# A change to a kernel

A Trainium2 kernel in Tile for eight cores. Each change is traced through the code before it is run; then its result is given, and at the end why.

## The inputs

From the reference program:

~~~python
kernel_name = 'mk_adaln_ffn_d2_seqx_r4_6f1d1e'
~~~

The reference program's inputs, by name, type and shape, before any split over the cores:

~~~text
x: bfloat16 [8, 256, 512]
cond_2048: bfloat16 [8, 512]
L0_cond_Wq: bfloat16 [256, 256]
L0_cond_Wo: bfloat16 [256, 256]
L0_ffn_w_router: bfloat16 [512, 8]
L0_ffn_w_gate: bfloat16 [8, 512, 352]
L0_ffn_w_up: bfloat16 [8, 512, 352]
L0_ffn_w_down: bfloat16 [8, 352, 512]
L1_cond_W_emb: bfloat16 [512, 1024]
L1_cond_b_emb: bfloat16 [1024]
L1_cond_g_norm: bfloat16 [512]
L1_cond_W_qkv: bfloat16 [512, 1536]
L1_cond_g_q: bfloat16 [32]
L1_cond_g_k: bfloat16 [32]
L1_cond_W_out: bfloat16 [512, 512]
L1_ffn_Wg: bfloat16 [1408, 512]
L1_ffn_Wu: bfloat16 [1408, 512]
L1_ffn_Wd: bfloat16 [512, 1408]
L1_ffn_Wr: bfloat16 [8, 512]
L1_ffn_Ag: bfloat16 [8, 16, 512]
L1_ffn_Bg: bfloat16 [8, 1408, 16]
L1_ffn_Au: bfloat16 [8, 16, 512]
L1_ffn_Bu: bfloat16 [8, 1408, 16]
L1_ffn_Ad: bfloat16 [8, 16, 1408]
L1_ffn_Bd: bfloat16 [8, 512, 16]
~~~

## The kernel

This version passes the check below. Parts that the changes do not touch are left out, as marked.

~~~python
from contextlib import ExitStack
import concourse.bass as bass
from concourse import mybir
from concourse.masks import make_identity
F32 = mybir.dt.float32
F16 = mybir.dt.float16
BF = mybir.dt.bfloat16
U32 = mybir.dt.uint32
AF = mybir.ActivationFunctionType
ALU = mybir.AluOpType
AX = mybir.AxisListType
PSUM = bass.MemoryType.PSUM
E = mybir.EngineType
CT = 320
CE = 96
SCALE = 32.0 ** -0.5
def input_shard_spec():
    return {
        "x": (("core_a", "core_b", "hbm"), None, None),
        "cond_2048": (("core_a", "core_b", "hbm"), None),
    }
def kernel(tc, ins, outs):
    nc = tc.nc
    x, cond = ins["x"], ins["cond_2048"]
    with ExitStack() as root:
        wp = root.enter_context(tc.tile_pool(name="w", bufs=1))
        ap = root.enter_context(tc.tile_pool(name="act", bufs=1))
        moe0 = ExitStack()
        w0 = moe0.enter_context(tc.tile_pool(name="w0", bufs=1))
        load = nc.sync.dma_start
        loadT = nc.sync.dma_start_transpose
        crow4 = wp.tile([4, 128], BF, name="crow4")
        load(crow4[:], cond[0].rearrange("(c p) -> c p", p=128))
        wqT = wp.tile([128, 2, 256], BF, name="wqT")
        nc.scalar.dma_start_transpose(wqT[:], ins["L0_cond_Wq"][:, :])
        x_sb = wp.tile([128, 2, 512], BF, name="x_sb")
        load(x_sb[:], x[0].rearrange("(k p) t -> p k t", p=128))
        nc.scalar.preload_act_table_set("natural_log_exp_and_others")
        woT = wp.tile([128, 2, 256], BF, name="woT")
        loadT(woT[:], ins["L0_cond_Wo"][:, :])
        wr0 = wp.tile([128, 4, 8], BF, name="wr0")
        load(wr0[:], ins["L0_ffn_w_router"].rearrange("(k p) e -> p k e", p=128))
        wg0 = w0.tile([128, 4, 8, 352], BF, name="wg0")
        wu0 = w0.tile([128, 4, 8, 352], BF, name="wu0")
        wd0 = w0.tile([128, 8, 3, 512], BF, name="wd0")
        def load_moe0(wg, wu, wd):
            for eh in range(4):
                for e in range(2 * eh, 2 * eh + 2):
                    load(wg[:, :, e, :], ins["L0_ffn_w_gate"][e].rearrange("(k p) f -> p k f", p=128))
                    load(wu[:, :, e, :], ins["L0_ffn_w_up"][e].rearrange("(k p) f -> p k f", p=128))
                    load(wd[:, e, 0:2, :], ins["L0_ffn_w_down"][e, 0:256].rearrange("(t p) d -> p t d", p=128))
                    load(wd[32:128, e, 2, :], ins["L0_ffn_w_down"][e, 256:352])
        load_moe0(wg0, wu0, wd0)
        rows = wp.tile([14, 128], BF, name="rows")
# ... lines 55 to 58 left out
        bgn = wp.tile([128, 8, 11, 16], BF, name="bgn")
        load(bgn[:], ins["L1_ffn_Bg"].rearrange("e (p j) r -> p e j r", j=11))
        bun = wp.tile([128, 8, 11, 16], BF, name="bun")
        load(bun[:], ins["L1_ffn_Bu"].rearrange("e (p j) r -> p e j r", j=11))
        bdn = wp.tile([128, 8, 4, 16], BF, name="bdn")
        load(bdn[:], ins["L1_ffn_Bd"].rearrange("e (p j) r -> p e j r", j=4))
        wemb = wp.tile([128, 4, 1024], BF, name="wemb")
        load(wemb[:], ins["L1_cond_W_emb"].rearrange("(k p) n -> p k n", p=128))
        wqkv = wp.tile([128, 4, 1536], BF, name="wqkv")
        load(wqkv[:], ins["L1_cond_W_qkv"].rearrange("(k p) n -> p k n", p=128))
        wout = wp.tile([128, 4, 512], BF, name="wout")
        load(wout[:], ins["L1_cond_W_out"].rearrange("(k p) n -> p k n", p=128))
        woutT = wp.tile([128, 4, 512], BF, name="woutT")
        loadT(woutT[:], ins["L1_cond_W_out"][:, :])
        wr1n = wp.tile([8, 512], BF, name="wr1n")
        load(wr1n[:], ins["L1_ffn_Wr"][:, :])
        agT = wp.tile([128, 4, 128], BF, name="agT")
        loadT(agT[:], ins["L1_ffn_Ag"].rearrange("e r d -> (e r) d"))
        auT = wp.tile([128, 4, 128], BF, name="auT")
        loadT(auT[:], ins["L1_ffn_Au"].rearrange("e r d -> (e r) d"))
        wgT = wp.tile([128, 4, 1408], BF, name="wgT")
        loadT(wgT[:], ins["L1_ffn_Wg"][:, :])
        wuT = wp.tile([128, 4, 1408], BF, name="wuT")
        loadT(wuT[:], ins["L1_ffn_Wu"][:, :])
        adT = wp.tile([128, 11, 128], BF, name="adT")
        loadT(adT[:], ins["L1_ffn_Ad"].rearrange("e r f -> (e r) f"))
        wdT = wp.tile([128, 11, 512], BF, name="wdT")
        loadT(wdT[:], ins["L1_ffn_Wd"][:, :])
        def band(t, val, pattern, width, cm):
            nc.gpsimd.memset(t, val)
            nc.gpsimd.affine_select(out=t, in_=t, pattern=pattern, base=0, channel_multiplier=cm,
                                    compare_op=ALU.is_ge, fill=0.0)
            nc.gpsimd.affine_select(out=t, in_=t, pattern=[[-a, n] for a, n in pattern], base=width - 1,
                                    channel_multiplier=-cm, compare_op=ALU.is_ge, fill=0.0)
        ident = wp.tile([128, 128], BF, name="ident")
        make_identity(nc, ident[:])
        ones = wp.tile([128, 128], BF, name="ones")
        nc.gpsimd.memset(ones[:], 1.0)
        upper = wp.tile([128, 128], BF, name="upper")
        nc.gpsimd.affine_select(out=upper[:], in_=ones[:], pattern=[[1, 128]], base=0, channel_multiplier=-1,
                                compare_op=ALU.is_gt, fill=0.0)
        iotaT = wp.tile([128, CT], F16, name="iotaT")
        nc.gpsimd.iota(iotaT[:], pattern=[[1, CT]], base=1, channel_multiplier=0, allow_small_or_imprecise_dtypes=True)
        tiny = wp.tile([128, 1], F32, name="tiny")
        nc.gpsimd.memset(tiny[:], 1e-30)
        c512 = wp.tile([128, 1], BF, name="c512")
        nc.gpsimd.memset(c512[:], 1.0 / 512)
        qn = ap.tile([128, 4, 257], BF, name="qn")
        nc.gpsimd.memset(qn[:, :, 256:257], 1.0)
        iota8 = wp.tile([128, 8], F32, name="iota8")
        nc.gpsimd.iota(iota8[:], pattern=[[1, 8]], base=0, channel_multiplier=0, allow_small_or_imprecise_dtypes=True)
        iotaC = wp.tile([128, CE], F16, name="iotaC")
        nc.gpsimd.iota(iotaC[:], pattern=[[1, CE]], base=1, channel_multiplier=0, allow_small_or_imprecise_dtypes=True)
        hsel = wp.tile([32, 8, 128], BF, name="hsel")
        band(hsel[:], 1.0, [[128, 8], [1, 128]], 32, -32)
        hselT = wp.tile([128, 8, 32], BF, name="hselT")
        band(hselT[:], 1.0 / 32, [[128, 8], [-32, 32]], 32, 1)
        msel = wp.tile([16, 3, 128], BF, name="msel")
        band(msel[:, 0:2, :], 2.0, [[128, 2], [1, 128]], 16, -16)
        nc.gpsimd.tensor_tensor(msel[:, 2, :], msel[:, 1, :], msel[:, 0, :], ALU.subtract)
        eps = wp.tile([128, 1], F32, name="eps")
        nc.gpsimd.memset(eps[:], 1e-6)
        nc.gpsimd.memset(wd0[0:32, :, 2, :], 0.0)
        def top2(ps, sa, pl, pre):
            lg = sa.tile([128, 2, 8], F32, name=pre + "lg")
            nc.vector.tensor_copy(lg[:], pl)
            mx = sa.tile([128, 2, 8], F32, name=pre + "mx")
            ix = sa.tile([128, 2, 8], U32, name=pre + "ix")
            ixf = sa.tile([128, 2, 8], F32, name=pre + "ixf")
            for t in range(2):
                nc.vector.max_with_indices(mx[:, t, :], ix[:, t, :], lg[:, t, :])
            nc.vector.tensor_copy(ixf[:], ix[:])
            oh = sa.tile([128, 2, 4, 8], BF, name=pre + "oh")
            nc.vector.tensor_tensor(oh[:, :, 0:2, :], iota8[:].unsqueeze(1).unsqueeze(1).to_broadcast([128, 2, 2, 8]),
                                    ixf[:, :, 0:2].unsqueeze(3).to_broadcast([128, 2, 2, 8]), ALU.is_equal)
            return lg, mx, oh
        order = ExitStack()
        order.enter_context(tc.manual_schedule(engines={E.PE, E.Activation, E.DVE}))
        zz = wp.tile([128, 512], BF, name="zz")
        nc.vector.memset(zz[:], 0.0)
        def warm(n, dst):
            for _ in range(n):
                nc.tensor.matmul(dst, lhsT=zz[:, 0:128], rhs=zz[:, 0:dst.shape[-1]], start=True, stop=True)
        hn = ap.tile([128, 2, 512], BF, name="hn")
        cols = ap.tile([128, 14], F32, name="cols")
        condT = ap.tile([128, 4], BF, name="condT")
        KS = (128, 128, 65)
        with tc.tile_pool(name="psA", bufs=1, space=PSUM) as ps, tc.tile_pool(name="sA", bufs=1) as sa:
            pwm = ps.tile([128, 512], F32, name="pwm", tag="o", bufs=2)
            warm(8, pwm[:])
            pc = ps.tile([128, 4], BF, name="pc", tag="q", bufs=2)
            nc.tensor.transpose(pc[:], crow4[:], ident[:4, :4])
            nc.vector.tensor_copy(condT[:], pc[:])
            pp = ps.tile([128, 4], F32, name="pp", tag="q", bufs=2)
            nc.tensor.matmul(pp[:], lhsT=upper[:], rhs=condT[:], start=True, stop=False)
            for i in range(1, 4):
                nc.tensor.matmul(pp[:, i:4], lhsT=ones[:], rhs=condT[:, 0:4 - i], start=False, stop=(i == 3))
            pos = sa.tile([128, 4], F32, name="pos")
            nc.vector.scalar_tensor_tensor(pos[:], pp[:], 1.0, condT[:], ALU.add, ALU.mult)
            sel = sa.tile([128, 4, CT + 1], BF, name="sel")
            for i in range(4):
                p = ps.tile([128, 256], F32, name="pqn", tag="o", bufs=2)
                for k in range(2):
                    nc.tensor.matmul(p[:], lhsT=x_sb[:, k, i * 128:(i + 1) * 128], rhs=wqT[:, k, :],
                                     start=(k == 0), stop=(k == 1))
                nc.scalar.copy(qn[:, i, 0:256], p[:])
                nc.vector.tensor_scalar(sel[:, i, 0:CT], iotaT[:], pos[:, i:i + 1], None, ALU.is_equal)
            nc.vector.tensor_scalar(sel[:, :, CT:CT + 1], condT[:].unsqueeze(2), -1.0, 1.0, ALU.mult, ALU.add)
            qcT = sa.tile([128, 2, CT], BF, name="qcT")
            v0 = sa.tile([128, 3, 256], BF, name="v0")
            used = sa.tile([128, 3, 32], BF, name="used")
            ctxT = sa.tile([128, 2, CT + 1], BF, name="ctxT")
            selT = sa.tile([128, 3, 512], BF, name="selT")
            wrc = sa.tile([128, 2, 3, 8], BF, name="wrc")
            es = {}
            def compact(m):
                p = ps.tile([128, CT], F32, name="pqc", tag="q", bufs=2)
                for i in range(4):
                    nc.tensor.matmul(p[:], lhsT=qn[:, i, m * 128:(m + 1) * 128], rhs=sel[:, i, 0:CT],
                                     start=(i == 0), stop=(i == 3))
                nc.vector.tensor_copy(qcT[:, m, :], p[:])
            def score(g, what, wn=3):
                s2 = ps.tile([128, 2, 512], F32, name="s2", tag="s2", bufs=2)
                if what == "t":
                    for r in range(4):
                        nc.tensor.matmul(s2[64 * (r // 2):64 * (r // 2) + 64, r % 2, 0:CT],
                                         lhsT=qcT[32 * r:32 * r + 32, g, 256:CT], rhs=qcT[32 * r:32 * r + 32, g, :],
                                         start=True, stop=True)
                else:
                    pr, j = what
# ... lines 189 to 194 left out
                e = es[g, what] = sa.tile([128, 2, CT], BF, name="e", tag="e", bufs=10)
                nc.scalar.activation(e[:], s2[:, :, 0:CT], AF.Exp, scale=SCALE)
            def values(k):
                p = ps.tile([128, 257], F32, name="pvc", tag="q", bufs=2)
                for h0, n in (((0, 128),) if k < 2 else ((0, 64), (64, 64))):
                    for i in range(4):
                        nc.tensor.matmul(p[h0:h0 + n, :], lhsT=sel[:, i, k * 128:k * 128 + n], rhs=qn[:, i, :],
                                         start=(i == 0), stop=(i == 3))
                nc.vector.tensor_copy(v0[:, k, :], p[:, 0:256])
                nc.vector.tensor_copy(used[:, k, :], p[:, 256:257].to_broadcast([128, 32]))
            acc = {}
            def pv(g, part):
                if part == 0:
                    acc[g] = [ps.tile([128, CT], F32, name="pctx", tag="o", bufs=2), ps.tile([128, CT], F32, name="pden", tag="o", bufs=2)]
# ... lines 209 to 222 left out
            def norm(g):
                rd = sa.tile([128, CT], F32, name="rd", tag="rd", bufs=2)
                nc.scalar.activation(rd[:], acc[g][1][:], AF.Ln, bias=tiny[:], scale=1.0)
                nc.scalar.activation(rd[:], rd[:], AF.Exp, scale=-1.0)
                nc.vector.tensor_tensor(ctxT[:, g, 0:CT], acc[g][0][:], rd[:], ALU.mult)
            def selt(k):
                p = ps.tile([128, 512], BF, name="pst", tag="q", bufs=2)
                for i in range(4):
                    nc.tensor.transpose(p[0:KS[k], i * 128:(i + 1) * 128], sel[:, i, k * 128:k * 128 + KS[k]], ident[:])
                nc.vector.tensor_copy(selT[0:KS[k], k, :], p[0:KS[k], :])
# ... lines 233 to 251 left out
            pm = ps.tile([128, 2], F32, name="pm", tag="q", bufs=2)
# ... lines 253 to 261 left out
            pwr = ps.tile([128, 3, 8], F32, name="pwr", tag="q", bufs=2)
# ... lines 263 to 269 left out
            pha = ps.tile([128, 2, 512], F32, name="pha", tag="s2", bufs=2)
            phb = ps.tile([128, 2, 512], F32, name="phb", tag="s2", bufs=2)
            ph = (pha[:, 0, 0:256], phb[:, 0, 0:256], pha[0:65, 1, 0:256])
            def wo(m):
                for k in range(3):
                    nc.tensor.matmul(ph[k], lhsT=ctxT[:, m, k * 128:k * 128 + KS[k]], rhs=woT[:, m, :], start=(m == 0), stop=(m == 1))
            wo(0)
            norm(1)
            ph0 = ps.tile([128, 512], F32, name="phn", tag="q", bufs=2)
            warm(5, ph0[:])
            wo(1)
            outc = sa.tile([128, 3, 256], BF, name="outc")
# ... lines 282 to 284 left out
            pl = ps.tile([128, 2, 8], F32, name="pl", tag="o", bufs=2)
            for t in range(2):
                for k in range(3):
                    for z in range(2):
                        nc.tensor.matmul(pl[:, t, :], lhsT=outc[0:KS[k], k, t * 128:(t + 1) * 128], rhs=wrc[0:KS[k], z, k, :],
                                         start=(k == 0 and z == 0), stop=(k == 2 and z == 1))
            mx = ap.tile([128, 2, 8], F32, name="mx0")
            msk = ap.tile([128, 2, 8], BF, name="msk")
            for t in range(2):
                nc.vector.max(mx[:, t, :], pl[:, t, :])
            nc.vector.tensor_tensor(msk[:], pl[:], mx[:, :, 1:2].to_broadcast([128, 2, 8]), ALU.is_ge)
            pp = ps.tile([128, 2, 8], F32, name="pp0", tag="o", bufs=2)
            for t in range(2):
                p = ph0 if t == 0 else ps.tile([128, 512], F32, name="phn", tag="q", bufs=2)
                for k in range(3):
                    nc.tensor.matmul(p[:], lhsT=outc[0:KS[k], k, t * 128:(t + 1) * 128], rhs=selT[0:KS[k], k, :], start=(k == 0), stop=(k == 2))
                if t == 0:
                    nc.tensor.matmul(pp[:], lhsT=upper[:], rhs=msk[:], start=True, stop=False)
                    nc.tensor.matmul(pp[:, 1, :], lhsT=ones[:], rhs=msk[:, 0, :], start=False, stop=True)
                nc.scalar.copy(hn[:, t, :], p[:])
            pos = ap.tile([128, 2, 8], F32, name="pos0")
            nc.vector.scalar_tensor_tensor(pos[:], pp[:], 1.0, msk[:], ALU.add, ALU.mult)
            nm0 = ap.tile([128, 2], F32, name="nm0")
            nc.gpsimd.tensor_scalar(nm0[:], mx[:, :, 0], -1.0, None, ALU.mult)
            ex0 = ap.tile([128, 2, 8], F32, name="ex0")
            for t in range(2):
                nc.scalar.activation(ex0[:, t, :], pl[:, t, :], AF.Exp, bias=nm0[:, t:t + 1])
            nc.scalar.preload_act_table_set("silu_and_others")
            nc.gpsimd.tensor_tensor(ex0[:], ex0[:], msk[:], ALU.mult)
        x1 = ap.tile([128, 2, 512], F32, name="x1")
        bgT = ap.tile([128, 1408], BF, name="bgT")
        buT = ap.tile([128, 1408], BF, name="buT")
        bdT = ap.tile([128, 512], BF, name="bdT")
        wr1 = ap.tile([128, 4, 8], BF, name="wr1")
        wry = ap.tile([128, 2, 4, 8], BF, name="wry")
        ss = ap.tile([128, 8], F32, name="ss")
        gs = ap.tile([128, 4], F32, name="gs")
        rstd = ap.tile([128, 2], F32, name="rstd")
        xr = ap.tile([128, 2, 512], BF, name="xr")
        with tc.tile_pool(name="psB", bufs=1, space=PSUM, reuse_waits="tile") as ps, \
                tc.tile_pool(name="sB", bufs=1, reuse_waits="tile") as sa:
            sel = sa.tile([128, 2, 8, CE], BF, name="sel0")
            xg = sa.tile([128, 8, 4, CE], BF, name="xg")
            def mksel(e):
                for t in range(2):
                    eng = nc.gpsimd if (t == 1 and e >= 4) else nc.vector
                    eng.tensor_scalar(sel[:, t, e, :], iotaC[:], pos[:, t, e:e + 1], None, ALU.is_equal)
            def gather(e):
                p = ps.tile([128, 4, CE], F32, name="pg", tag="y", bufs=2)
                if e == 0:
                    warm(3, p[:].rearrange("p k s -> p (k s)"))
                for k in range(4):
                    for t in range(2):
                        nc.tensor.matmul(p[:, k, :], lhsT=hn[:, t, k * 128:(k + 1) * 128], rhs=sel[:, t, e, :],
                                         start=(t == 0), stop=(t == 1))
                if e % 2:
                    nc.scalar.copy(xg[:, e], p[:])
                else:
                    nc.vector.tensor_copy(xg[:, e], p[:])
            F0 = (0, 128, 224)
            hs = {}
            def gateup(e):
                gu = ps.tile([128, 2, 512], F32, name="gu", tag="gu", bufs=2)
                for c, wt in enumerate((wg0, wu0)):
                    for f in range(3):
                        for k in range(4):
                            nc.tensor.matmul(gu[:, c, f * CE:(f + 1) * CE], lhsT=wt[:, k, e, F0[f]:F0[f] + 128],
                                             rhs=xg[:, e, k, :], start=(k == 0), stop=(k == 3))
                sg = sa.tile([128, 3 * CE], BF, name="sg", tag="sg", bufs=2)
                nc.scalar.activation(sg[:], gu[:, 0, 0:3 * CE], AF.Silu)
                hs[e] = sa.tile([128, 3, CE], BF, name="hh", tag="hh", bufs=3)
                nc.vector.tensor_tensor(hs[e][:].rearrange("p f s -> p (f s)"), sg[:], gu[:, 1, 0:3 * CE], ALU.mult)
            ys = {}
            def down0(e):
                p = ps.tile([CE, 512], F32, name="py0", tag="y", bufs=2)
                for f in range(3):
                    nc.tensor.matmul(p[:], lhsT=hs[e][:, f, :], rhs=wd0[:, e, f, :], start=(f == 0), stop=(f == 2))
                ys[e] = sa.tile([CE, 512], BF, name="y0", tag="y0", bufs=3)
                nc.scalar.activation(ys[e][:], p[:], AF.Copy, scale=csl[:, e:e + 1])
            po = [ps.tile([128, 512], F32, name=f"po{t}", tag=f"po{t}") for t in range(2)]
            def combine(e):
                for t in range(2):
                    nc.tensor.matmul(po[t][:], lhsT=selT[:, t, e, :], rhs=ys[e][:], start=False, stop=(e == 7))
            chunks = []
            for src, dst, n in ((bgn, bgT, 11), (bun, buT, 11), (bdn, bdT, 4)):
                src2 = sa.tile([128, n, 8, 16], BF, name="src2", tag="src2", bufs=3)
                nc.gpsimd.tensor_copy(src2[:], src[:].rearrange("p e j r -> p j e r"))
                chunks += [(src2, dst, n, j0) for j0 in range(0, n, 4)]
            def lorat(i):
                src2, dst, n, j0 = chunks[i]
                dv = dst[:].rearrange("q (p j) -> q j p", j=n)
                jn = min(4, n - j0)
                p = ps.tile([128, 4, 128], BF, name="pbt", tag="y", bufs=2)
                for j in range(jn):
                    nc.tensor.transpose(p[:, j, :], src2[:, j0 + j].rearrange("p e r -> p (e r)"), ident[:])
                nc.vector.tensor_copy(dv[:, j0:j0 + jn, :], p[:, 0:jn, :])
            mksel(0)
            mksel(1)
            gather(0)
            mksel(2)
# ... lines 385 to 390 left out
            coef = sa.tile([128, 2, 8], BF, name="coef")
            sc0 = sa.tile([128, 2], F32, name="sc0")
            nc.vector.tensor_reduce(sc0[:], ex0[:], AX.X, ALU.add)
            nc.vector.reciprocal(sc0[:], sc0[:])
            nc.vector.tensor_tensor(coef[:], ex0[:], sc0[:].unsqueeze(2).to_broadcast([128, 2, 8]), ALU.mult)
            gateup(1)
            gather(3)
            pcs = ps.tile([CE, 8], F32, name="pcs", tag="y", bufs=2)
            for e in range(8):
                for t in range(2):
                    nc.tensor.matmul(pcs[:, e:e + 1], lhsT=sel[:, t, e, :], rhs=coef[:, t, e:e + 1], start=(t == 0), stop=(t == 1))
            csl = sa.tile([CE, 8], F32, name="csl")
            nc.vector.tensor_copy(csl[:], pcs[:])
# ... lines 404 to 406 left out
            selT = sa.tile([CE, 2, 8, 128], BF, name="selT0")
            for t in range(2):
                p = ps.tile([CE, 8, 128], BF, name="pst0", tag="y", bufs=2)
                for e in range(8):
                    nc.tensor.transpose(p[:, e, :], sel[:, t, e, :], ident[:])
                if t == 0:
                    nc.scalar.copy(selT[:, t], p[:])
                else:
                    nc.vector.tensor_copy(selT[:, t], p[:])
            down0(1)
            for t in range(2):
                nc.tensor.matmul(po[t][:], lhsT=ident[:], rhs=x_sb[:, t, :], start=True, stop=False)
            for e in range(3, 8):
                gateup(e)
                if e + 2 < 8:
                    gather(e + 2)
                combine(e - 3)
                down0(e - 1)
                lorat(e - 3)
            combine(5)
            pss = ps.tile([128, 8], F32, name="pss", tag="gu", bufs=2)
            for c in range(8):
                for k in range(4):
                    nc.tensor.matmul(pss[:, c:c + 1], lhsT=wemb[:, k, c * 128:(c + 1) * 128], rhs=condT[:, k:k + 1],
                                     start=(k == 0), stop=(k == 3))
            pw = ps.tile([128, 4, 8], BF, name="pw", tag="gu", bufs=2)
            for k in range(4):
                nc.tensor.transpose(pw[:, k, :], wr1n[:, k * 128:(k + 1) * 128], ident[:8, :8])
            nc.vector.tensor_copy(wr1[:], pw[:])
            pr_ = ps.tile([128, 14], BF, name="pr", tag="gu", bufs=2)
            nc.tensor.transpose(pr_[:], rows[:], ident[:14, :14])
            nc.vector.tensor_copy(cols[:], pr_[:])
            nc.vector.tensor_tensor(ss[:], pss[:], cols[:, 0:8], ALU.add)
            nc.vector.scalar_tensor_tensor(gs[:], ss[:, 0:4], 1.0, cols[:, 8:12], ALU.add, ALU.mult)
            down0(7)
            nc.scalar.preload_act_table_set("natural_log_exp_and_others")
            combine(6)
            lorat(5)
            pwy = ps.tile([128, 4, 8], F32, name="pwy", tag="gu", bufs=2)
# ... lines 446 to 449 left out
            wry32 = sa.tile([128, 4, 8], F32, name="wry32")
            nc.vector.tensor_tensor(wry32[:], pwy[:], wr1[:], ALU.add)
            nc.vector.tensor_copy(wry[:, 0], wry32[:])
            nc.vector.tensor_tensor(wry[:, 1], wry32[:], wry[:, 0], ALU.subtract)
            combine(7)
            lorat(6)
            pwm = ps.tile([128, 512], F32, name="pwm1", tag="gu", bufs=2)
            warm(10, pwm[:])
            junk = sa.tile([128, 2, 512], BF, name="junk")
            sq = sa.tile([128, 2], F32, name="sq")
            lr = sa.tile([128, 2], F32, name="lr")
            for t in range(2):
                nc.scalar.activation(junk[:, t, :], po[t][:], AF.Square, accum_out=sq[:, t:t + 1])
                nc.scalar.activation(lr[:, t:t + 1], sq[:, t:t + 1], AF.Ln, bias=eps[:], scale=1.0 / 512)
                nc.scalar.activation(rstd[:, t:t + 1], lr[:, t:t + 1], AF.Exp, scale=-0.5)
                nc.vector.tensor_scalar(xr[:, t, :], po[t][:], rstd[:, t:t + 1], None, ALU.mult)
            for t in range(2):
                nc.scalar.copy(x1[:, t, :], po[t][:])
        moe0.close()
        yT = ap.tile([128, 4, 256], BF, name="yT")
        oT = ap.tile([128, 4, 256], BF, name="oT")
        oTl = ap.tile([128, 4, 256], BF, name="oTl")
        with tc.tile_pool(name="psC", bufs=1, space=PSUM, reuse_waits="tile") as ps, \
                tc.tile_pool(name="sC", bufs=1, reuse_waits="tile") as sa:
            px = [ps.tile([128, 2, 256], BF, name=f"px{z}", tag="o", bufs=2) for z in range(2)]
            for t in range(2):
                for k in range(4):
                    nc.tensor.transpose(px[k // 2][:, k % 2, t * 128:(t + 1) * 128], xr[:, t, k * 128:(k + 1) * 128], ident[:])
            xnT = sa.tile([128, 4, 256], BF, name="xnT")
            for k in (0, 2, 1, 3):
                src = px[k // 2][:, k % 2, :]
                if k // 2:
                    nc.scalar.activation(xnT[:, k, :], src, AF.Identity, bias=ss[:, 4 + k:5 + k], scale=gs[:, k:k + 1])
                else:
                    nc.vector.tensor_scalar(xnT[:, k, :], src, gs[:, k:k + 1], ss[:, 4 + k:5 + k], ALU.mult, ALU.add)
            qg = sa.tile([128, 4, 2, 256], F32, name="qg")
            qk = sa.tile([128, 4, 2, 256], BF, name="qk")
            sqk = sa.tile([128, 4, 2, 256], BF, name="sqk")
            v1 = sa.tile([128, 2, 512], BF, name="v1")
            pms = ps.tile([32, 256], F32, name="pms", tag="o", bufs=2)
            def meansq(hb):
                for c in range(2):
                    nc.tensor.matmul(pms[:], lhsT=hselT[:, 2 * hb + c, :], rhs=sqk[:, hb, c, :],
                                     start=(hb == 0 and c == 0), stop=(hb == 3 and c == 1))
            def vproj(t):
                p = ps.tile([128, 512], F32, name="pv1", tag="pq", bufs=2)
                for k in range(4):
                    nc.tensor.matmul(p[:], lhsT=xnT[:, k, t * 128:(t + 1) * 128], rhs=wqkv[:, k, 1024:1536],
                                     start=(k == 0), stop=(k == 3))
                nc.vector.tensor_copy(v1[:, t, :], p[:])
            for hb in range(4):
                p = ps.tile([128, 2, 256], F32, name="pqk", tag="pq", bufs=2)
# ... lines 502 to 516 left out
            rl = sa.tile([32, 256], F32, name="rl")
            ri = sa.tile([32, 256], F32, name="ri")
            rh = sa.tile([32, 2, 256], BF, name="rh")
# ... lines 520 to 524 left out
            def normqk(hb):
                pb = ps.tile([128, 2, 256], F32, name="pb", tag="pq", bufs=2)
                if hb == 0:
                    warm(3, pb[:].rearrange("p a b -> p (a b)"))
                for c in range(2):
                    for z in range(2):
                        nc.tensor.matmul(pb[:, c, :], lhsT=hsel[:, 2 * hb + c, :], rhs=rh[:, z, :],
                                         start=(z == 0), stop=(z == 1))
                nc.vector.tensor_tensor(qk[:, hb], pb[:], qg[:, hb], ALU.mult)
            def score1(pair):
                hb, r0 = pair // 2, 2 * (pair % 2)
                s2 = ps.tile([128, 2, 2, 256], F32, name="s21", tag="s2", bufs=2)
                for j in range(2):
                    for r in range(2):
                        b = 32 * (r0 + r)
                        nc.tensor.matmul(s2[:, r, j, :], lhsT=qk[b:b + 32, hb, 1, j * 128:(j + 1) * 128],
                                         rhs=qk[b:b + 32, hb, 0, :], start=True, stop=True)
                e1[pair] = sa.tile([128, 2, 2, 256], BF, name="e1", tag="e1", bufs=4)
                nc.scalar.activation(e1[pair][:], s2[:], AF.Exp, scale=SCALE)
            def pv1(hb):
                pctx = pc1[:, hb % 2, :]
                pden = ps.tile([128, 256], F32, name="pden1", tag="pq", bufs=2)
                for p, w in ((pden[:], 1), (pctx, 0)):
                    for j in range(2):
                        for r in range(4):
                            h = 4 * hb + r
                            lw = ones[:, 0:32] if w else v1[:, j, 32 * h:32 * h + 32]
                            nc.tensor.matmul(p[32 * r:32 * r + 32], lhsT=lw, rhs=e1[2 * hb + r // 2][:, r % 2, j, :],
                                             start=(j == 0), stop=(j == 1), skip_group_check=True, tile_position=(0, 32 * r))
                rd = sa.tile([128, 256], F32, name="rd1", tag="rd1", bufs=2)
                if hb < 3:
                    nc.vector.reciprocal(rd[:], pden[:])
                else:
                    nc.scalar.activation(rd[:], pden[:], AF.Ln)
                    nc.scalar.activation(rd[:], rd[:], AF.Exp, scale=-1.0)
                o32 = sa.tile([128, 256], F32, name="o32", tag="o32", bufs=2)
                nc.vector.tensor_tensor(o32[:], pctx, rd[:], ALU.mult)
                if hb < 3:
                    nc.gpsimd.tensor_copy(oT[:, hb, :], o32[:])
                else:
                    nc.scalar.copy(oT[:, hb, :], o32[:])
                eng = nc.gpsimd if hb < 3 else nc.vector
                eng.tensor_tensor(oTl[:, hb, :], o32[:], oT[:, hb, :], ALU.subtract)
            normqk(0)
            normqk(1)
# ... lines 570 to 573 left out
            pc1 = ps.tile([128, 2, 256], F32, name="pc1", tag="o", bufs=2)
            pwm = ps.tile([128, 512], F32, name="pwm2", tag="o", bufs=2)
# ... lines 576 to 580 left out
                if pair % 2:
                    pv1(pair // 2)
            warm(6, pwm[:])
        with tc.tile_pool(name="sD", bufs=1, reuse_waits="tile") as sa, tc.tile_pool(name="psD", bufs=1, space=PSUM, reuse_waits="tile") as ps:
            mine = [[sa.tile([128, 256], BF, name=f"mine{t}{c}") for c in range(2)] for t in range(2)]
            ab = sa.tile([128, 2, 256], BF, name="ab0")
            ab1 = sa.tile([128, 2, 256], BF, name="ab1")
            mk = sa.tile([128, 2, 256], F32, name="mk")
            gus, hbs = {}, sa.tile([128, 11, 256], BF, name="hbs")
            hss = {}
            pd = ps.tile([128, 2, 256], F32, name="pd", tag="pd")
            def base(f):
                fs = slice(f * 128, (f + 1) * 128)
                gu = gus[f] = ps.tile([128, 2, 256], F32, name="gu1", tag="gu", bufs=5)
                for c, wt in enumerate((wgT, wuT)):
                    for k in range(4):
                        nc.tensor.matmul(gu[:, c, :], lhsT=wt[:, k, fs], rhs=yT[:, k, :],
                                         start=(c == 0 and k == 0), stop=(k == 3), skip_group_check=True)
            def lora(f, v):
                fs = slice(f * 128, (f + 1) * 128)
                a = ab if v == 1 else ab1
                for c, wt in enumerate((bgT, buT)):
                    nc.tensor.matmul(gus[f][:, c, :], lhsT=wt[:, fs], rhs=a[:, c, :], start=False, stop=True, skip_group_check=True)
            def act(f, v):
                sg = sa.tile([128, 256], BF, name="sg1", tag="sg", bufs=6)
                nc.scalar.activation(sg[:], gus[f][:, 0, :], AF.Silu)
                if v:
                    hss[f, v] = sa.tile([128, 256], BF, name="hh1", tag="hh", bufs=6)
                    dst = hss[f, v][:]
                else:
                    dst = hbs[:, f, :]
                nc.vector.tensor_tensor(dst, sg[:], gus[f][:, 1, :], ALU.mult)
            def down(f, v):
                nc.tensor.matmul(pd[:, v - 1, :], lhsT=adT[:, f, :], rhs=hss[f, v][:],
                                 start=(f == 0 and v == 1), stop=(f == 10), skip_group_check=True)
            pl = ps.tile([128, 2, 8], F32, name="pl1", tag="t", bufs=2)
# ... lines 617 to 623 left out
            py = [ps.tile([128, 2, 256], F32, name=f"py{m2}", tag="gu", bufs=5) for m2 in range(2)]
            def yproj(m):
                for k in range(4):
                    nc.tensor.matmul(py[m // 2][:, m % 2, :], lhsT=wout[:, k, m * 128:(m + 1) * 128], rhs=oT[:, k, :],
                                     start=(k == 0), stop=(k == 3 and m >= 2))
                if m < 2:
                    nc.tensor.matmul(py[0][:, m, :], lhsT=ident[:], rhs=oT[:, m, :], start=False, stop=True)
# ... lines 631 to 634 left out
            pt = ps.tile([16, 256], BF, name="pt1", tag="t", bufs=2)
# ... lines 636 to 639 left out
            ohT = sa.tile([16, 256], BF, name="ohT")
            nc.vector.tensor_copy(ohT[:], pt[:])
            nm = sa.tile([128, 2], F32, name="nm")
            nc.gpsimd.tensor_scalar(nm[:], mx[:, :, 0], -1.0, None, ALU.mult)
            ex = sa.tile([128, 2, 8], F32, name="ex")
            sm = sa.tile([128, 2], F32, name="sm")
# ... lines 646 to 649 left out
            N = 11
            pk = ps.tile([128, 2, 256], F32, name="pk", tag="t", bufs=2)
            for c in range(2):
                nc.tensor.matmul(pk[:, c, :], lhsT=msel[:, 2 * c, :], rhs=ohT[:], start=True, stop=True)
            pa = ps.tile([128, 2, 256], F32, name="pa", tag="t", bufs=2)
# ... lines 655 to 657 left out
            pas = sa.tile([128, 2, 256], F32, name="pas")
# ... lines 659 to 661 left out
            def weights():
                nc.vector.reciprocal(sm[:], sm[:])
                wts = sa.tile([128, 2, 2], F32, name="wts")
# ... lines 665 to 667 left out
                pt = ps.tile([16, 256], BF, name="pt2", tag="t", bufs=2)
                for t in range(2):
                    nc.tensor.transpose(pt[:, t * 128:(t + 1) * 128], oh[:, t, 2:4, :].rearrange("p c e -> p (c e)"), ident[:])
                owT = sa.tile([16, 256], BF, name="owT")
                nc.vector.tensor_copy(owT[:], pt[:])
                yield
                pk = ps.tile([128, 2, 256], F32, name="pk2", tag="t", bufs=2)
# ... lines 675 to 685 left out
            if True:
# ... lines 687 to 705 left out
                dm = sa.tile([128, 2, 256], F32, name="dm")
                nc.vector.tensor_tensor(dm[:], pd[:], mk[:], ALU.mult)
                dms = sa.tile([128, 256], BF, name="dms")
                nc.vector.tensor_tensor(dms[:], dm[:, 0, :], dm[:, 1, :], ALU.add)
                for c in range(2):
                    for t in range(2):
                        cs = slice(c * 256, (c + 1) * 256)
                        ts = slice(t * 128, (t + 1) * 128)
                        po = ps.tile([128, 256], F32, name="pf", tag="t", bufs=2)
# ... lines 715 to 719 left out
            every = [[sa.tile([128, 8, 256], BF, name=f"every{t}{c}") for c in range(2)] for t in range(2)]
# ... lines 721 to 730 left out
~~~

## The check

Each version is built for the chip and then run in the instruction-level simulator with its race detector on. The run must end, and the outputs must be finite and agree with the reference within bounds. A version can fail by a data race, a semaphore race, a deadlock, NaN or inf, wrong values, a read of memory that it has not written, or a refusal by the build. The simulator fills memory that was never written with NaN and refuses most reads of bytes that still belong to an earlier tile. Tile gives a tile its slot at its first write; tiles of one tag take their slots in the order in which the code first writes them, while other ready work may be reordered; a deadlock over slots is found when the kernel is built.

## Change 1, to the kernel above

~~~diff
--- before.py
+++ after.py
@@ -14,6 +14,7 @@
 CT = 320
 CE = 96
 SCALE = 32.0 ** -0.5
+LIMITS = (-1.0, float(CT), float(CE), 2.0, (78.0 * SCALE) ** 2)
 def input_shard_spec():
     return {
         "x": (("core_a", "core_b", "hbm"), None, None),
@@ -134,6 +135,9 @@
             return lg, mx, oh
         order = ExitStack()
         order.enter_context(tc.manual_schedule(engines={E.PE, E.Activation, E.DVE}))
+        lim = wp.tile([128, 5], F32, name="lim")
+        for c, v in enumerate(LIMITS):
+            nc.gpsimd.memset(lim[:, c:c + 1], v)
         zz = wp.tile([128, 512], BF, name="zz")
         nc.vector.memset(zz[:], 0.0)
         def warm(n, dst):
@@ -153,7 +157,7 @@
             nc.tensor.matmul(pp[:], lhsT=upper[:], rhs=condT[:], start=True, stop=False)
             for i in range(1, 4):
                 nc.tensor.matmul(pp[:, i:4], lhsT=ones[:], rhs=condT[:, 0:4 - i], start=False, stop=(i == 3))
-            pos = sa.tile([128, 4], F32, name="pos")
+            pos = posA = ap.tile([128, 4], F32, name="pos")
             nc.vector.scalar_tensor_tensor(pos[:], pp[:], 1.0, condT[:], ALU.add, ALU.mult)
             sel = sa.tile([128, 4, CT + 1], BF, name="sel")
             for i in range(4):
@@ -312,6 +316,7 @@
             nc.scalar.preload_act_table_set("silu_and_others")
             nc.gpsimd.tensor_tensor(ex0[:], ex0[:], msk[:], ALU.mult)
         x1 = ap.tile([128, 2, 512], F32, name="x1")
+        flag = ap.tile([1, 1], mybir.dt.int32, name="flag")
         bgT = ap.tile([128, 1408], BF, name="bgT")
         buT = ap.tile([128, 1408], BF, name="buT")
         bdT = ap.tile([128, 512], BF, name="bdT")
@@ -378,6 +383,18 @@
                 for j in range(jn):
                     nc.tensor.transpose(p[:, j, :], src2[:, j0 + j].rearrange("p e r -> p (e r)"), ident[:])
                 nc.vector.tensor_copy(dv[:, j0:j0 + jn, :], p[:, 0:jn, :])
+            sq0 = sa.tile([128, 4, 256], BF, name="sq0")
+            nc.gpsimd.tensor_tensor(sq0[:], qn[:, :, 0:256], qn[:, :, 0:256], ALU.mult)
+            big = sa.tile([128, 5], F32, name="big")
+            def bounds():
+                qs = sa.tile([128, 32], F32, name="qs")
+                nc.vector.tensor_reduce(qs[:], sq0[:].rearrange("p i (h d) -> p (i h) d", d=32), AX.X, ALU.add)
+                nc.vector.tensor_reduce(big[:, 0:1], qs[:], AX.X, ALU.max)
+                nc.vector.tensor_reduce(big[:, 1:2], posA[:], AX.X, ALU.max)
+                nc.vector.tensor_reduce(big[:, 2:3], pos[:].rearrange("p t e -> p (t e)"), AX.X, ALU.max)
+                two = sa.tile([128, 2], F32, name="two")
+                nc.vector.tensor_reduce(two[:], msk[:], AX.X, ALU.add)
+                nc.vector.tensor_reduce(big[:, 3:4], two[:], AX.X, ALU.max)
             mksel(0)
             mksel(1)
             gather(0)
@@ -423,6 +440,8 @@
                 combine(e - 3)
                 down0(e - 1)
                 lorat(e - 3)
+                if e == 5:
+                    bounds()
             combine(5)
             pss = ps.tile([128, 8], F32, name="pss", tag="gu", bufs=2)
             for c in range(8):
@@ -438,6 +457,11 @@
             nc.vector.tensor_copy(cols[:], pr_[:])
             nc.vector.tensor_tensor(ss[:], pss[:], cols[:, 0:8], ALU.add)
             nc.vector.scalar_tensor_tensor(gs[:], ss[:, 0:4], 1.0, cols[:, 8:12], ALU.add, ALU.mult)
+            gg = sa.tile([128, 1], F32, name="gg")
+            nc.gpsimd.tensor_tensor(gg[:], cols[:, 12:13], cols[:, 13:14], ALU.mult)
+            nc.gpsimd.tensor_tensor(big[:, 4:5], gg[:], gg[:], ALU.mult)
+            over = sa.tile([128, 5], BF, name="over")
+            nc.vector.tensor_tensor(over[:], big[:], lim[:], ALU.is_gt)
             down0(7)
             nc.scalar.preload_act_table_set("natural_log_exp_and_others")
             combine(6)
@@ -451,6 +475,11 @@
             nc.vector.tensor_tensor(wry32[:], pwy[:], wr1[:], ALU.add)
             nc.vector.tensor_copy(wry[:, 0], wry32[:])
             nc.vector.tensor_tensor(wry[:, 1], wry32[:], wry[:, 0], ALU.subtract)
+            pfl = ps.tile([1, 5], F32, name="pfl", tag="gu", bufs=2)
+            nc.tensor.matmul(pfl[:], lhsT=ones[:, 0:1], rhs=over[:], start=True, stop=True)
+            nfl = sa.tile([1, 1], F32, name="nfl")
+            nc.vector.tensor_reduce(nfl[:], pfl[:], AX.X, ALU.add)
+            nc.vector.tensor_scalar(flag[:], nfl[:], 0.5, None, ALU.is_gt)
             combine(7)
             lorat(6)
             pwm = ps.tile([128, 512], F32, name="pwm1", tag="gu", bufs=2)
@@ -581,6 +610,158 @@
                 if pair % 2:
                     pv1(pair // 2)
             warm(6, pwm[:])
+        order.close()
+        bad = nc.values_load(flag[:], min_val=0, max_val=1)
+        with tc.If(bad != 0):
+            with tc.tile_pool(name="sS", bufs=1, reuse_waits="tile") as sa, tc.tile_pool(name="psS", bufs=1, space=PSUM, reuse_waits="tile") as ps:
+                def softmax_pv(s, n, rowmask, uniform, values, dst_of):
+                    m = sa.tile([128, 1], F32, name="sm_m", tag="sm_m", bufs=2)
+                    nc.vector.tensor_reduce(m[:], s, AX.X, ALU.max)
+                    nc.vector.tensor_scalar(m[:], m[:], -SCALE, None, ALU.mult)
+                    e = sa.tile([128, n], F32, name="sm_e", tag="sm_e", bufs=2)
+                    d = sa.tile([128, 1], F32, name="sm_d", tag="sm_d", bufs=2)
+                    nc.scalar.activation(e[:], s, AF.Exp, bias=m[:], scale=SCALE, accum_out=d[:])
+                    nc.vector.reciprocal(d[:], d[:])
+                    pr = sa.tile([128, n], BF, name="sm_p", tag="sm_p", bufs=2)
+                    if rowmask is not None:
+                        nc.vector.tensor_tensor(d[:], d[:], rowmask, ALU.mult)
+                        nc.vector.tensor_scalar(pr[:], e[:], d[:], uniform, ALU.mult, ALU.add)
+                    else:
+                        nc.vector.tensor_scalar(pr[:], e[:], d[:], None, ALU.mult)
+                    pt = ps.tile([128, n], BF, name="sm_pt", tag="pt", bufs=2)
+                    for k in range(n // 128):
+                        nc.tensor.transpose(pt[:, k * 128:(k + 1) * 128], pr[:, k * 128:(k + 1) * 128], ident[:])
+                    pts = sa.tile([128, n], BF, name="sm_pts", tag="sm_pts", bufs=2)
+                    nc.vector.tensor_copy(pts[:], pt[:])
+                    o = ps.tile([128, 128], F32, name="sm_o", tag="o", bufs=2)
+                    b = dst_of
+                    for k in range(n // 128):
+                        nc.tensor.matmul(o[b:b + 32, :], lhsT=values(k), rhs=pts[:, k * 128:(k + 1) * 128],
+                                         start=(k == 0), stop=(k == n // 128 - 1), tile_position=(0, b))
+                    return o[b:b + 32, :]
+                qT = sa.tile([128, 2, 512], BF, name="s_qT")
+                for m in range(2):
+                    p = ps.tile([128, 512], F32, name="s_p", tag="p", bufs=2)
+                    for k in range(2):
+                        nc.tensor.matmul(p[:], lhsT=wqT[:, k, m * 128:(m + 1) * 128], rhs=x_sb[:, k, :], start=(k == 0), stop=(k == 1))
+                    nc.vector.tensor_copy(qT[:, m, :], p[:])
+                neg = sa.tile([1, 512], BF, name="s_neg")
+                nc.sync.dma_start(neg[:], cond[:, :])
+                nc.vector.tensor_scalar(neg[:], neg[:], -1.0, 1e30, ALU.add, ALU.mult)
+                row = sa.tile([128, 4], F32, name="s_row")
+                nc.vector.tensor_copy(row[:], condT[:])
+                uni = sa.tile([128, 4], F32, name="s_uni")
+                nc.vector.tensor_scalar(uni[:], row[:], -1.0 / 512, 1.0 / 512, ALU.mult, ALU.add)
+                cT = sa.tile([128, 2, 512], BF, name="s_cT")
+                for h in range(8):
+                    b = 32 * (h % 4)
+                    for i in range(4):
+                        s = ps.tile([128, 512], F32, name="s_s", tag="p", bufs=2)
+                        nc.tensor.matmul(s[:], lhsT=qT[b:b + 32, h // 4, i * 128:(i + 1) * 128], rhs=qT[b:b + 32, h // 4, :], start=True, stop=False)
+                        nc.tensor.matmul(s[:], lhsT=ones[0:1, :], rhs=neg[:], start=False, stop=True)
+                        o = softmax_pv(s[:], 512, row[:, i:i + 1], uni[:, i:i + 1], lambda k, h=h: qn[:, k, 32 * h:32 * h + 32], b)
+                        nc.vector.tensor_copy(cT[b:b + 32, h // 4, i * 128:(i + 1) * 128], o)
+                hT = sa.tile([128, 4, 256], BF, name="s_hT")
+                for t in range(4):
+                    p = ps.tile([128, 256], F32, name="s_ph", tag="p", bufs=2)
+                    for k in range(2):
+                        nc.tensor.matmul(p[:], lhsT=cT[:, k, t * 128:(t + 1) * 128], rhs=woT[:, k, :], start=(k == 0), stop=(k == 1))
+                    nc.vector.tensor_copy(hT[:, t, :], p[:])
+                pl = ps.tile([128, 2, 8], F32, name="s_pl", tag="p", bufs=2)
+                for t in range(2):
+                    for k in range(4):
+                        nc.tensor.matmul(pl[:, t, :], lhsT=hT[:, k, t * 128:(t + 1) * 128], rhs=wr0[:, k, :], start=(k == 0), stop=(k == 3))
+                lg, mx, oh = top2(ps, sa, pl[:], "s0")
+                ed = sa.tile([128, 2], F32, name="s_ed")
+                nc.vector.tensor_tensor(ed[:], mx[:, :, 1], mx[:, :, 0], ALU.subtract)
+                nc.scalar.activation(ed[:], ed[:], AF.Exp)
+                w = sa.tile([128, 2, 2], F32, name="s_w")
+                nc.vector.tensor_scalar(w[:, :, 0], ed[:], 1.0, None, ALU.add)
+                nc.vector.reciprocal(w[:, :, 0], w[:, :, 0])
+                nc.vector.tensor_tensor(w[:, :, 1], ed[:], w[:, :, 0], ALU.mult)
+                ohw = sa.tile([128, 2, 2, 8], F32, name="s_ohw")
+                nc.vector.tensor_tensor(ohw[:], oh[:, :, 0:2, :], w[:].unsqueeze(3).to_broadcast([128, 2, 2, 8]), ALU.mult)
+                coef = sa.tile([128, 2, 8], F32, name="s_coef")
+                nc.vector.tensor_tensor(coef[:], ohw[:, :, 0], ohw[:, :, 1], ALU.add)
+                nc.vector.tensor_copy(x1[:], x_sb[:])
+                wd = sa.tile([128, 3, 512], BF, name="s_wd")
+                nc.vector.memset(wd[0:32, 2, :], 0.0)
+                for e in range(8):
+                    wgu = sa.tile([128, 2, 4, 352], BF, name="s_wgu")
+                    nc.sync.dma_start(wgu[:, 0], ins["L0_ffn_w_gate"][e].rearrange("(k p) f -> p k f", p=128))
+                    nc.sync.dma_start(wgu[:, 1], ins["L0_ffn_w_up"][e].rearrange("(k p) f -> p k f", p=128))
+                    nc.sync.dma_start(wd[:, 0:2, :], ins["L0_ffn_w_down"][e, 0:256].rearrange("(t p) d -> p t d", p=128))
+                    nc.sync.dma_start(wd[32:128, 2, :], ins["L0_ffn_w_down"][e, 256:352])
+                    hh = sa.tile([128, 3, 256], BF, name="s_hh")
+                    for f, f0 in enumerate((0, 128, 224)):
+                        gu = ps.tile([128, 2, 256], F32, name="s_gu", tag="p", bufs=2)
+                        for c in range(2):
+                            for k in range(4):
+                                nc.tensor.matmul(gu[:, c, :], lhsT=wgu[:, c, k, f0:f0 + 128], rhs=hT[:, k, :], start=(k == 0), stop=(k == 3))
+                        g = sa.tile([128, 256], F32, name="s_g", tag="s_g")
+                        nc.vector.tensor_copy(g[:], gu[:, 0, :])
+                        ex = sa.tile([128, 256], F32, name="s_ex", tag="s_ex")
+                        nc.vector.scalar_tensor_tensor(ex[:], g[:], -1.0, g[:], ALU.mult, ALU.min)
+                        nc.scalar.activation(ex[:], ex[:], AF.Exp)
+                        nu = sa.tile([128, 256], F32, name="s_nu", tag="s_nu")
+                        nc.vector.tensor_scalar(nu[:], g[:], 0.0, None, ALU.is_ge)
+                        nc.vector.tensor_tensor(nu[:], nu[:], ex[:], ALU.max)
+                        nc.vector.tensor_scalar(ex[:], ex[:], 1.0, None, ALU.add)
+                        nc.vector.reciprocal(ex[:], ex[:])
+                        nc.vector.tensor_tensor(nu[:], nu[:], ex[:], ALU.mult)
+                        nc.vector.tensor_tensor(nu[:], nu[:], g[:], ALU.mult)
+                        nc.vector.tensor_tensor(hh[:, f, :], nu[:], gu[:, 1, :], ALU.mult)
+                    for t in range(2):
+                        p = ps.tile([128, 512], F32, name="s_py", tag="p", bufs=2)
+                        for f in range(3):
+                            nc.tensor.matmul(p[:], lhsT=hh[:, f, t * 128:(t + 1) * 128], rhs=wd[:, f, :], start=(f == 0), stop=(f == 2))
+                        nc.vector.scalar_tensor_tensor(x1[:, t, :], p[:], coef[:, t, e:e + 1], x1[:, t, :], ALU.mult, ALU.add)
+                xs = sa.tile([128, 2, 512], BF, name="s_xs")
+                xT = sa.tile([128, 4, 256], BF, name="s_xT")
+                jk = sa.tile([128, 512], F32, name="s_jk")
+                st = sa.tile([128, 2], F32, name="s_st")
+                for t in range(2):
+                    nc.scalar.activation(jk[:], x1[:, t, :], AF.Square, accum_out=st[:, t:t + 1])
+                    nc.scalar.activation(st[:, t:t + 1], st[:, t:t + 1], AF.Ln, bias=eps[:], scale=1.0 / 512)
+                    nc.scalar.activation(st[:, t:t + 1], st[:, t:t + 1], AF.Exp, scale=-0.5)
+                    nc.vector.tensor_scalar(xs[:, t, :], x1[:, t, :], st[:, t:t + 1], None, ALU.mult)
+                for k in range(4):
+                    p = ps.tile([128, 256], BF, name="s_px", tag="pt", bufs=2)
+                    for t in range(2):
+                        nc.tensor.transpose(p[:, t * 128:(t + 1) * 128], xs[:, t, k * 128:(k + 1) * 128], ident[:])
+                    nc.vector.tensor_scalar(xT[:, k, :], p[:], gs[:, k:k + 1], ss[:, 4 + k:5 + k], ALU.mult, ALU.add)
+                qkT = sa.tile([128, 2, 4, 256], BF, name="s_qkT")
+                v1 = sa.tile([128, 2, 512], BF, name="s_v1")
+                for t in range(2):
+                    for c in range(3):
+                        p = ps.tile([128, 512], F32, name="s_pq", tag="p", bufs=2)
+                        for k in range(4):
+                            nc.tensor.matmul(p[:], lhsT=xT[:, k, t * 128:(t + 1) * 128], rhs=wqkv[:, k, c * 512:(c + 1) * 512], start=(k == 0), stop=(k == 3))
+                        if c == 2:
+                            nc.vector.tensor_copy(v1[:, t, :], p[:])
+                            continue
+                        nc.scalar.activation(jk[:], p[:], AF.Square)
+                        hs = sa.tile([128, 16], F32, name="s_hs", tag="s_hs", bufs=2)
+                        nc.vector.tensor_reduce(hs[:], jk[:].rearrange("p (h d) -> p h d", d=32), AX.X, ALU.add)
+                        nc.scalar.activation(hs[:], hs[:], AF.Ln, bias=eps[:], scale=1.0 / 32)
+                        nc.scalar.activation(hs[:], hs[:], AF.Exp, scale=-0.5)
+                        qh = sa.tile([128, 512], BF, name="s_qh", tag="s_qh", bufs=2)
+                        nc.vector.tensor_tensor(qh[:].rearrange("p (h d) -> p h d", d=32), p[:].rearrange("p (h d) -> p h d", d=32),
+                                                hs[:].unsqueeze(2).to_broadcast([128, 16, 32]), ALU.mult)
+                        for hb in range(4):
+                            pt = ps.tile([128, 128], BF, name="s_pt", tag="pt", bufs=2)
+                            nc.tensor.transpose(pt[:], qh[:, hb * 128:(hb + 1) * 128], ident[:])
+                            nc.vector.tensor_scalar(qkT[:, c, hb, t * 128:(t + 1) * 128], pt[:], cols[:, 12 + c:13 + c], None, ALU.mult)
+                for h in range(16):
+                    b, hb = 32 * (h % 4), h // 4
+                    for i in range(2):
+                        isl = slice(i * 128, (i + 1) * 128)
+                        s = ps.tile([128, 256], F32, name="s_s1", tag="p", bufs=2)
+                        nc.tensor.matmul(s[:], lhsT=qkT[b:b + 32, 0, hb, isl], rhs=qkT[b:b + 32, 1, hb, :], start=True, stop=True)
+                        o = softmax_pv(s[:], 256, None, None, lambda k, h=h: v1[:, k, 32 * h:32 * h + 32], b)
+                        nc.vector.tensor_copy(oT[b:b + 32, hb, isl], o)
+                        nc.vector.tensor_tensor(oTl[b:b + 32, hb, isl], o, oT[b:b + 32, hb, isl], ALU.subtract)
+        order.enter_context(tc.manual_schedule(engines={E.PE, E.Activation, E.DVE}))
         with tc.tile_pool(name="sD", bufs=1, reuse_waits="tile") as sa, tc.tile_pool(name="psD", bufs=1, space=PSUM, reuse_waits="tile") as ps:
             mine = [[sa.tile([128, 256], BF, name=f"mine{t}{c}") for c in range(2)] for t in range(2)]
             ab = sa.tile([128, 2, 256], BF, name="ab0")
~~~

### Trace

1. The hunks, in order:
   - `LIMITS` is a constant of five floats.
   - `lim` [128,5] F32 in `wp`, filled by five Pool memsets.
   - `pos` of stage A moves to pool `ap`, also named `posA`.
   - `flag` [1,1] int32 in `ap`.
   - `sq0`, `big`, `bounds()` in `sB`; `bounds()` is called at e == 5.
   - `gg`, `big[:, 4:5]` and `over`.
   - `pfl`, PSUM tag "gu", then `nfl` and `flag`.
   - `order.close()`, `values_load`, and a `tc.If` body with pools `sS` and `psS` (tags "pt", "o", "p", two slots each) that rewrites `x1`, `oT`, `oTl`. Then `manual_schedule` is entered again.

2. Is the branch taken at all? `LIMITS[0]` is -1.0. `big[:, 0:1]` is the max over `qs`, which are sums of squares from `sq0`, so it is at least 0. `over[:, 0]` is then 1 on all 128 partitions, `pfl[0,0]` is 128, `nfl` is at least 128, and `flag` is 1 on any finite input. Every run executes the fallback, so all of it counts.

3. Are all bytes behind `flag` written? Columns 0 to 3 of `big` come from `bounds()`, column 4 from the Pool product. `lim` gets columns 0 to 4. `posA` is written by the `scalar_tensor_tensor` in stage A, and inside `bounds()` the name `pos` is the later `pos0` tile [128,2,8]. `qn[:, :, 0:256]` is written for i = 0..3. Pool operands here are all SBUF. All written.

4. Can tag "gu" lock with the extra `pfl`? First writes run pss, pw, pr, pwy, pfl, pwm1 over two slots. `pw` is freed by the copy to `wr1`, so `pr` takes that slot. The copy to `cols` frees `pr`, and the `ss` add frees `pss`. `pwy` and `pfl` need one slot each, and `pfl`'s operand `over` depends on `cols` and Pool work only. `pwm1` follows once `pwy` or `pfl` is read, and those DVE readers stand before it. No cycle.

5. Does `sB` still fit? Printed bytes per partition:
   - `wp` about 85,700, `w0` 69,632, `ap` about 17,450 (23,600 with yT, oT, oTl).
   - `sB` about 30,000.
   - Together about 208,900 at the larger `ap`; growth about 2,260 (sq0 2,048, qs 128, small ones), giving about 211,150 against about 212,800.

   The left-out lines may add a little, so this is narrow but not shown to fail. By the time `sS` opens, `moe0` has returned 69,632 bytes, ample for its roughly 45 KB. `psS` takes six banks, with `psC` closed and `psD` not open.

6. The fallback's score matmuls, for head h and query block i:
   `nc.tensor.matmul(s[:], lhsT=qT[b:b + 32, ...], rhs=qT[b:b + 32, ...], start=True, stop=False)`
   `nc.tensor.matmul(s[:], lhsT=ones[0:1, :], rhs=neg[:], start=False, stop=True)`.
   `s` is [128,512] F32, exactly one bank, all four quadrants. For h = 0, b = 0: the first uses rows 0 to 31, the second row 0, the same row tile. For h = 1, b = 32: the first occupies row group 32 to 63, the second row group 0. For h = 7, b = 96: row group 96 against row group 0.

7. Is the pair ordered when the row tiles differ? Both are TensorE instructions, so no semaphore is put between them; they have queue order only. The Trainium skill's PSUM page says different row tiles may not access one PSUM bank at the same time, that software must synchronise them, and that two such writes of one tiling mode into one bank × quadrant raise the collision error. The TensorE page says matmuls on different row groups run concurrently, starting about 4 ns apart. Here each streams 512 columns over the same bank and the same 128 partitions. MATMULs starting and completing in program order does not keep the two streams apart. No instruction lies between them that waits on the first.

8. Does existing code do likewise? In `score("t")`, rows r = 0 and r = 2 share bank 0 but write partitions 0 to 63 and 64 to 127, separate quadrants; r = 0 and r = 1 use separate banks. In `score1`, index r picks the bank, and each row group keeps its own. Those layouts keep row tiles apart; the new mask matmul does not. The pair meets for 6 of 8 heads times 4 blocks, 24 times. Step 7 therefore stands as a PSUM conflict, first at h = 1, i = 0.

9. The rest of `softmax_pv`. `sm_pt` is a bf16 transpose of even, contiguous runs. The `o` matmuls have K = 128 and column tile b, matching output partitions b..b+31. `pr` for unselected rows is e·0 + 1/512, with `uni` = (1 - cond)/512. `neg` is 0 or -1e30, finite in bf16, and Exp of it gives 0. No NaN arises.

10. The expert loop. `wd[0:32, 2, :]` is zeroed once, and the loads touch rows 32 to 127 only, so the overlap at f0 = 224 adds nothing. The sigmoid uses exp(-|g|): for g ≥ 0, 1/(1+ex); for g < 0, ex/(1+ex). Bounded. Each vector instruction has one PSUM tensor input at most (`gu[:, 1, :]` with `nu`, `p` with `x1`). `s_pl` and `s_gu` close one accumulation group before the next starts in the bank.

11. Layer 1. `s_s1` is one matmul per bank use, and slot reuse waits for the reader, so row groups do not meet there. `xT` uses `gs` and `ss`, both written in stage B. `cols[:, 12 + c]` supplies the two norm columns. `oT` and `oTl` are written for all 16 heads and both blocks. `hT` in bf16 feeds the router, where the main path used a split weight; a near-tie could flip an expert, which is possible but undecidable on the page.

12. `order.close()` followed by `enter_context` reuses an emptied ExitStack, legal in Python. The `If` runs on all engines from `flag`; how `values_load` orders its read inside Tile is not shown, and `flag` is a tracked tile.

13. Weighing: the new code looks well fed with data, and the limit of -1.0 forces the fallback. The one concrete fault is step 7: the K = 32 score matmul at row tile 32, 64 or 96 and the K = 1 mask matmul at row tile 0, accumulating into one bank with only queue order. It would be met at the second head, before any output check. Narrow space and router rounding are lesser possibilities. The forecast is a PSUM bank conflict.

Verdict before the run: it fails with a data race (chance of passing: 30 in 100).

### Result

The version failed with a data race.

~~~text
concourse.bass_interp.WorkerRaceCondition: Worker process crashed during simulation: 1 (exit code 1), 2 (exit code 1), 3 (exit code 1), 4 (exit code 1), 5 (exit code 1), 6 (exit code 1), 7 (exit code 1), 8 (exit code 1)
Worker 1 raised bass_rust.PsumBankConflict: PSUM bank conflict (core 0): PE WRITE(s_s_1623) and the earlier PE WRITE(s_s_1623) both use PSUM bank 0, partitions 0-31, and nothing orders them: the earlier instruction is PE instruction #1656 and engine PE is only synchronized with PE instructions through #1644. PSUM collision: two Tensor Engine matmuls from different row tiles (stationary operands at SBUF partitions 32 and 0, tiling mode 32x128) write the same PSUM bank quadrant (partitions 0-127 and 0-127) without ordering. The PE array runs different row tiles of one tiling mode concurrently; o [cut]
Prior Instruction I-1624 :  PE Matmult wait:S[Activation_88]>=76 out=[dt.float32@s_s_1623_set:[[512, 128], [1, 512]]] in=[dt.bfloat16@s_qT_1502_set+32768:[[1024, 32], [1, 512]], dt.bfloat16@s_qT_1502_set+32768:[[1024, 32], [1, 128]]] start_tensor_calc=True stop_tensor_calc=False tile_size=(32, 128) tile_position=(32, 0) ldweights=False  layer=timed_kernel
Current Instruction I-1625 :  PE Matmult out=[dt.float32@s_s_1623_set:[[512, 128], [1, 512]]] in=[dt.bfloat16@s_neg_1511_set:[[512, 1], [1, 512]], dt.bfloat16@ones_187_set:[[128, 1], [1, 128]]] start_tensor_calc=False stop_tensor_calc=True tile_size=(32, 128) tile_position=(0, 0) ldweights=False  update:S[PE_88]+=2 layer=timed_kernel
Prior Instruction Traceback:
File "kernel.py", line 660, in kernel
nc.tensor.matmul(s[:], lhsT=qT[b:b + 32, h // 4, i * 128:(i + 1) * 128], rhs=qT[b:b + 32, h // 4, :], start=True, stop=False)
~~~

## Trying a fix

Steps 6 and 7 found it: `I-1624` is the `qT` score at row tile 32, `I-1625` the `ones`/`neg` mask at row tile 0, both into `s_s_1623`, bank 0, with nothing ordering them. Each mask matmul needs its head's row tile; the message is cut.

~~~diff
--- before.py
+++ after.py
@@ -646,7 +646,8 @@
                         nc.tensor.matmul(p[:], lhsT=wqT[:, k, m * 128:(m + 1) * 128], rhs=x_sb[:, k, :], start=(k == 0), stop=(k == 1))
                     nc.vector.tensor_copy(qT[:, m, :], p[:])
-                neg = sa.tile([1, 512], BF, name="s_neg")
-                nc.sync.dma_start(neg[:], cond[:, :])
-                nc.vector.tensor_scalar(neg[:], neg[:], -1.0, 1e30, ALU.add, ALU.mult)
+                neg = sa.tile([128, 512], BF, name="s_neg")
+                for b in range(0, 128, 32):
+                    nc.sync.dma_start(neg[b:b + 1, :], cond[:, :])
+                    nc.vector.tensor_scalar(neg[b:b + 1, :], neg[b:b + 1, :], -1.0, 1e30, ALU.add, ALU.mult)
                 row = sa.tile([128, 4], F32, name="s_row")
                 nc.vector.tensor_copy(row[:], condT[:])
@@ -659,5 +660,5 @@
                         s = ps.tile([128, 512], F32, name="s_s", tag="p", bufs=2)
                         nc.tensor.matmul(s[:], lhsT=qT[b:b + 32, h // 4, i * 128:(i + 1) * 128], rhs=qT[b:b + 32, h // 4, :], start=True, stop=False)
-                        nc.tensor.matmul(s[:], lhsT=ones[0:1, :], rhs=neg[:], start=False, stop=True)
+                        nc.tensor.matmul(s[:], lhsT=ones[b:b + 1, :], rhs=neg[b:b + 1, :], start=False, stop=True)
                         o = softmax_pv(s[:], 512, row[:, i:i + 1], uni[:, i:i + 1], lambda k, h=h: qn[:, k, 32 * h:32 * h + 32], b)
                         nc.vector.tensor_copy(cT[b:b + 32, h // 4, i * 128:(i + 1) * 128], o)
~~~

Score and mask now start at the same partition `b`, so both use one row tile and queue order suffices within the bank. Only partitions 0, 32, 64 and 96 of `neg` are written and read. The tile keeps 1,024 bytes per partition. Three DMAs are added. What remains is what the stop at the second head hid: router rounding with bf16 `hT`, or a fault later in the fallback. A pass is the likelier outcome. Chance of passing: 72 in 100.

The patched version passed the check.

The run confirms that the pairing by row tile clears the check and that no later fault stops it there; no chip ran the patched version. The patch cures the fault without adding a wait between the two matmuls, and keeps the mask, the fallback and the forced branch. Besides the three added DMAs it costs three more small Vector instructions. The printed code shows no other place to mend.

## Why change 1 failed

The deciding rule is in the Trainium skill's PSUM page: different row tiles may not access one bank at the same time, and software must order them. Queue order does not do so. Before the change no fallback line existed, and the printed row-sliced scores kept their row tiles in separate banks or quadrants. A chip would be harmed too: that page measured error 1004 for such writes at four or more fp32 columns per matmul.

The trace in hindsight. The forecast was right, and by the real cause; steps 6 and 7 decided it. The count of 24 pairs in step 8 holds.

One detail of step 4 is false by the printed code: `over` does not depend on "`cols` and Pool work only", since columns 0 to 3 of `big` come from the Vector engine reductions in `bounds()`. Those stand earlier in the code and use no "gu" slot, so the step's conclusion holds.

Step 5's space totals rested partly on left-out lines; the build reaching simulation settles that the space sufficed, and likewise that step 4's slot order on "gu" does not lock. Step 12 left the ordering of `values_load` open; the failing run did enter the arm, and the patched version passed with that line untouched. Step 11's router near-tie is settled for this check's inputs by the same pass.

To carry over. When two matmuls, accumulating or not, write the same quadrant of one PSUM bank and no wait separates them, work out the row tile of each from its stationary operand's partitions, for every loop value and not only for the first head. If the row tiles differ and the two are of one tiling mode, give both matmuls one row tile, move one output to another bank or quadrant, or order the second after the first has completed.
